# Row gathers held until the hot tables are done, with a uniform one-unit-ahead schedule for transposes and placement

A Trainium2 kernel in raw Bass, reviewed for correctness before it was run.

## The reference

~~~python
import numpy as np
import jax
import jax.numpy as jnp
def _softmax(x, axis=-1):
    return jax.nn.softmax(x, axis=axis)
def _gelu(x):
    return jax.nn.gelu(x, approximate=True)
def _silu(x):
    return jax.nn.silu(x)
def _sigmoid(x):
    return jax.nn.sigmoid(x)
def _layernorm(x, axis=-1, eps=1e-05):
    m = jnp.mean(x, axis=axis, keepdims=True)
    v = jnp.var(x, axis=axis, keepdims=True)
    return (x - m) / jnp.sqrt(v + eps)
def _scatter_add(tgt, idx, src, axis=0):
    return tgt.at[idx].add(src)
def _segment_sum(src, seg, n):
    return jax.ops.segment_sum(src, seg, n)
kernel_name = 'mk_dlrm_tower_d1_rec_r8_90fccf'
def setup_inputs(seed: int=0):
    np.random.seed(seed)
    _w = jnp.asarray
    def _rec_inputs():
        import jax
        import jax.numpy as jnp
        _tk = jax.random.key(seed)
        ids = jnp.stack([jax.random.randint(jax.random.fold_in(_tk, 200 + f), (512,), 0, v, jnp.int32) for f, v in enumerate([1250, 1000, 1250, 1250, 12500, 1250, 125000, 1000, 12500, 1250, 1250, 1250, 12500, 1000, 12500, 12500, 1000, 12500, 1250, 1000, 1250, 1000, 12500, 1000, 1250, 1000])], axis=1)
        tbl_0 = 0.05 * jax.random.normal(jax.random.fold_in(_tk, 500 + 0), (1250, 128), jnp.float32)
        tbl_1 = 0.05 * jax.random.normal(jax.random.fold_in(_tk, 500 + 1), (1000, 128), jnp.float32)
        tbl_2 = 0.05 * jax.random.normal(jax.random.fold_in(_tk, 500 + 2), (1250, 128), jnp.float32)
        tbl_3 = 0.05 * jax.random.normal(jax.random.fold_in(_tk, 500 + 3), (1250, 128), jnp.float32)
        tbl_4 = 0.05 * jax.random.normal(jax.random.fold_in(_tk, 500 + 4), (12500, 128), jnp.float32)
        tbl_5 = 0.05 * jax.random.normal(jax.random.fold_in(_tk, 500 + 5), (1250, 128), jnp.float32)
        tbl_6 = 0.05 * jax.random.normal(jax.random.fold_in(_tk, 500 + 6), (125000, 128), jnp.float32)
        tbl_7 = 0.05 * jax.random.normal(jax.random.fold_in(_tk, 500 + 7), (1000, 128), jnp.float32)
        tbl_8 = 0.05 * jax.random.normal(jax.random.fold_in(_tk, 500 + 8), (12500, 128), jnp.float32)
        tbl_9 = 0.05 * jax.random.normal(jax.random.fold_in(_tk, 500 + 9), (1250, 128), jnp.float32)
        tbl_10 = 0.05 * jax.random.normal(jax.random.fold_in(_tk, 500 + 10), (1250, 128), jnp.float32)
        tbl_11 = 0.05 * jax.random.normal(jax.random.fold_in(_tk, 500 + 11), (1250, 128), jnp.float32)
        tbl_12 = 0.05 * jax.random.normal(jax.random.fold_in(_tk, 500 + 12), (12500, 128), jnp.float32)
        tbl_13 = 0.05 * jax.random.normal(jax.random.fold_in(_tk, 500 + 13), (1000, 128), jnp.float32)
        tbl_14 = 0.05 * jax.random.normal(jax.random.fold_in(_tk, 500 + 14), (12500, 128), jnp.float32)
        tbl_15 = 0.05 * jax.random.normal(jax.random.fold_in(_tk, 500 + 15), (12500, 128), jnp.float32)
        tbl_16 = 0.05 * jax.random.normal(jax.random.fold_in(_tk, 500 + 16), (1000, 128), jnp.float32)
        tbl_17 = 0.05 * jax.random.normal(jax.random.fold_in(_tk, 500 + 17), (12500, 128), jnp.float32)
        tbl_18 = 0.05 * jax.random.normal(jax.random.fold_in(_tk, 500 + 18), (1250, 128), jnp.float32)
        tbl_19 = 0.05 * jax.random.normal(jax.random.fold_in(_tk, 500 + 19), (1000, 128), jnp.float32)
        tbl_20 = 0.05 * jax.random.normal(jax.random.fold_in(_tk, 500 + 20), (1250, 128), jnp.float32)
        tbl_21 = 0.05 * jax.random.normal(jax.random.fold_in(_tk, 500 + 21), (1000, 128), jnp.float32)
        tbl_22 = 0.05 * jax.random.normal(jax.random.fold_in(_tk, 500 + 22), (12500, 128), jnp.float32)
        tbl_23 = 0.05 * jax.random.normal(jax.random.fold_in(_tk, 500 + 23), (1000, 128), jnp.float32)
        tbl_24 = 0.05 * jax.random.normal(jax.random.fold_in(_tk, 500 + 24), (1250, 128), jnp.float32)
        tbl_25 = 0.05 * jax.random.normal(jax.random.fold_in(_tk, 500 + 25), (1000, 128), jnp.float32)
        _rk = jax.random.fold_in(_tk, 7)
        r_dense_features = -0.000520686 + 1.00062 * jax.random.normal(jax.random.fold_in(_rk, 101), (512, 128), jnp.float32)
        W_top1 = 0.0405887 * jax.random.normal(jax.random.fold_in(_tk, 801), (607, 512), jnp.float32)
        W_top2 = 0.0441942 * jax.random.normal(jax.random.fold_in(_tk, 802), (512, 256), jnp.float32)
        W_top3 = 0.0625 * jax.random.normal(jax.random.fold_in(_tk, 803), (256, 1), jnp.float32)
        b_top1 = jnp.zeros((512,), jnp.float32)
        b_top2 = jnp.zeros((256,), jnp.float32)
        return (r_dense_features, ids, tbl_0, tbl_1, tbl_2, tbl_3, tbl_4, tbl_5, tbl_6, tbl_7, tbl_8, tbl_9, tbl_10, tbl_11, tbl_12, tbl_13, tbl_14, tbl_15, tbl_16, tbl_17, tbl_18, tbl_19, tbl_20, tbl_21, tbl_22, tbl_23, tbl_24, tbl_25, W_top1, b_top1, W_top2, b_top2, W_top3)
    r_dense_features, ids, tbl_0, tbl_1, tbl_2, tbl_3, tbl_4, tbl_5, tbl_6, tbl_7, tbl_8, tbl_9, tbl_10, tbl_11, tbl_12, tbl_13, tbl_14, tbl_15, tbl_16, tbl_17, tbl_18, tbl_19, tbl_20, tbl_21, tbl_22, tbl_23, tbl_24, tbl_25, W_top1, b_top1, W_top2, b_top2, W_top3 = _rec_inputs()
    def _L0_rec_setup():
        import jax, jax.numpy as jnp
        import numpy as np
        NUM_SPARSE = 26
        EMBED_DIM = 128
        BATCH = 2048
        key = jax.random.key(seed)
        k1, k2 = jax.random.split(key)
        dense_features = jax.random.normal(k1, (BATCH, EMBED_DIM), dtype=jnp.float32)
        sparse_features = jax.random.normal(k2, (BATCH, NUM_SPARSE, EMBED_DIM), dtype=jnp.float32)
        return {'dense_features': dense_features, 'sparse_features': sparse_features}
    _L0_rec_all = _L0_rec_setup()
    _L0_rec_in = {k: v for k, v in _L0_rec_all.items() if k in ()}
    del _L0_rec_all
    return {'r_dense_features': r_dense_features, 'ids': ids, 'tbl_0': tbl_0, 'tbl_1': tbl_1, 'tbl_2': tbl_2, 'tbl_3': tbl_3, 'tbl_4': tbl_4, 'tbl_5': tbl_5, 'tbl_6': tbl_6, 'tbl_7': tbl_7, 'tbl_8': tbl_8, 'tbl_9': tbl_9, 'tbl_10': tbl_10, 'tbl_11': tbl_11, 'tbl_12': tbl_12, 'tbl_13': tbl_13, 'tbl_14': tbl_14, 'tbl_15': tbl_15, 'tbl_16': tbl_16, 'tbl_17': tbl_17, 'tbl_18': tbl_18, 'tbl_19': tbl_19, 'tbl_20': tbl_20, 'tbl_21': tbl_21, 'tbl_22': tbl_22, 'tbl_23': tbl_23, 'tbl_24': tbl_24, 'tbl_25': tbl_25, 'W_top1': W_top1, 'b_top1': b_top1, 'W_top2': W_top2, 'b_top2': b_top2, 'W_top3': W_top3}
def reference(r_dense_features, ids, tbl_0, tbl_1, tbl_2, tbl_3, tbl_4, tbl_5, tbl_6, tbl_7, tbl_8, tbl_9, tbl_10, tbl_11, tbl_12, tbl_13, tbl_14, tbl_15, tbl_16, tbl_17, tbl_18, tbl_19, tbl_20, tbl_21, tbl_22, tbl_23, tbl_24, tbl_25, W_top1, b_top1, W_top2, b_top2, W_top3):
    import jax
    import jax.numpy as jnp
    def _L0_rec_ref(dense_features, sparse_features):
        import jax, jax.numpy as jnp
        import numpy as np
        NUM_SPARSE = 26
        EMBED_DIM = 128
        BATCH = 2048
        F = NUM_SPARSE + 1
        combined = jnp.concatenate([dense_features[:, None, :], sparse_features], axis=1)
        interactions = jnp.einsum('bfd,bgd->bfg', combined, combined)
        iu, ju = jnp.triu_indices(F, k=1)
        interactions_flat = interactions[:, iu, ju]
        return jnp.concatenate([dense_features, interactions_flat], axis=1)
    e = jnp.stack([tbl_0[ids[:, 0]], tbl_1[ids[:, 1]], tbl_2[ids[:, 2]], tbl_3[ids[:, 3]], tbl_4[ids[:, 4]], tbl_5[ids[:, 5]], tbl_6[ids[:, 6]], tbl_7[ids[:, 7]], tbl_8[ids[:, 8]], tbl_9[ids[:, 9]], tbl_10[ids[:, 10]], tbl_11[ids[:, 11]], tbl_12[ids[:, 12]], tbl_13[ids[:, 13]], tbl_14[ids[:, 14]], tbl_15[ids[:, 15]], tbl_16[ids[:, 16]], tbl_17[ids[:, 17]], tbl_18[ids[:, 18]], tbl_19[ids[:, 19]], tbl_20[ids[:, 20]], tbl_21[ids[:, 21]], tbl_22[ids[:, 22]], tbl_23[ids[:, 23]], tbl_24[ids[:, 24]], tbl_25[ids[:, 25]]], axis=1)
    z = _L0_rec_ref(r_dense_features, e)
    z = z.reshape(z.shape[0], -1)
    h = jnp.concatenate([z, r_dense_features], axis=1)
    h = jnp.maximum(h @ W_top1 + b_top1, 0.0)
    h = jnp.maximum(h @ W_top2 + b_top2, 0.0)
    y = h @ W_top3
    return y
_drawn_inputs = setup_inputs
def setup_inputs(seed=0):
    import zlib
    import numpy as np
    out = dict(_drawn_inputs(seed))
    spreads = {'b_top1': (0.0, 0.1), 'b_top2': (0.0, 0.1)}
    factors = {}
    for name, (base, spread) in spreads.items():
        noise = np.random.default_rng([zlib.crc32(name.encode()), seed]).standard_normal(out[name].shape)
        drawn = base * np.exp(spread * noise) if base else spread * noise
        out[name] = jnp.asarray(drawn.astype(out[name].dtype))
    for name, factor in factors.items():
        out[name] = (out[name] * factor).astype(out[name].dtype)
    return out
~~~

## The kernel before

This version passed the check below.

~~~python
from contextlib import ExitStack
import numpy as np
import concourse.bass as bass
from concourse import mybir
F32 = mybir.dt.float32
F32R = mybir.dt.float32r
I32 = mybir.dt.int32
ALU = mybir.AluOpType
ACT = mybir.ActivationFunctionType
TABLES = 26
FEATURES = TABLES + 1
SLOTS = 32
COLUMNS = 14
PAIR_PARTS = 4
HOT = (1, 7, 13, 16, 19, 21)
GATHERED = tuple(i for i in range(TABLES) if i not in HOT)
UNIT = 32
TOGETHER = 4
GATHERS = len(GATHERED) // TOGETHER
GROUPS = (range(0, 4), range(4, GATHERS))
EARLY = (1, 2, 3, 4)
TURN_AFTER = {4: 0, 5: 1, 6: 3, 7: 5, 8: 6, 9: 8, 10: 9, 11: 10, 12: 11, 13: 12, 14: 13, 15: 14}
LAYER1_AFTER = ((0,), (1, 2), (3,), ())
LATE = {13: 1, 14: 1}
FEATURE_OF = (0, *(1 + i for i in HOT), *(1 + i for i in GATHERED))
def pair_places():
    for k in range(4):
        for g in range(SLOTS):
            for i in range(PAIR_PARTS):
                c = 4 * i + k
                if g >= FEATURES or c >= COLUMNS:
                    yield 32 * k + g, i, None, False
                elif c + 1 <= g <= c + 13:
                    yield 32 * k + g, i, (c, g), False
                elif c + 14 < FEATURES and g != c + 14:
                    yield 32 * k + g, i, (min(g, c + 14), max(g, c + 14)), True
                else:
                    yield 32 * k + g, i, None, False
def dlrm_program(nc, ids, gathered_tables, hot_ids, hot_tables, dense, w_dense, w_pairs, w2, columns,
                 late_rows, y):
    batch, dim = dense.shape
    P = 128
    tiles, units = batch // P, P // UNIT
    hidden1, hidden2 = w_pairs.shape[2], w2.shape[1]
    n1, n2 = hidden1 // P, hidden2 // P
    quads = UNIT // 4
    n_hot = len(HOT)
    hot_rows = [next(r for r in range(P, 0, -1) if table.shape[0] % r == 0) for table in hot_tables]
    hot_parts = [table.shape[0] // r for table, r in zip(hot_tables, hot_rows)]
    max_parts = max(hot_parts)
    n_groups = len(GROUPS)
    ring = 8
    hot_list = [(n, c) for n in range(n_hot) for c in range(hot_parts[n])]
    act_share = [i for i, (n, c) in enumerate(hot_list) if c % 4 == 3]
    assert GATHERS == 5 and P // UNIT == TOGETHER and hidden1 == 512 and 1 + n_hot + TOGETHER * GATHERS == FEATURES
    with ExitStack() as ctx:
        def sbuf(name, shape, dt=F32):
            return ctx.enter_context(nc.sbuf_tensor(name, shape, dt))
        def psum(name, shape):
            return ctx.enter_context(nc.psum_tensor(name, shape, F32))
        def sem(name):
            return ctx.enter_context(nc.semaphore(name))
        ids_sb = sbuf("ids_sb", [P, tiles * units + 1, GATHERS], I32)
        row_at = sbuf("row_at", [P, tiles * units, GATHERS], I32)
        rows = sbuf("rows", [P, tiles * units, GATHERS, dim])
        dense_rows = sbuf("dense_rows", [P, tiles, dim])
        whole_t = sbuf("whole_t", [P, 1 + n_hot, batch])
        features_t = sbuf("features_t", [P, P, SLOTS])
        pairs = sbuf("pairs", [P, 2, PAIR_PARTS, P])
        late_sb = sbuf("late_sb", [P, PAIR_PARTS], I32)
        w_pairs_sb = sbuf("w_pairs_sb", [P, PAIR_PARTS, hidden1])
        w_dense_sb = sbuf("w_dense_sb", [P, 2, hidden1])
        w_dense_sum = sbuf("w_dense_sum", [P, hidden1])
        w2_sb = sbuf("w2_sb", [P, n1, hidden2])
        columns_sb = sbuf("columns_sb", [P, n1 + n2 + n2])
        b1_sb, b2_sb, w3_sb = columns_sb[:, 0:n1], columns_sb[:, n1:n1 + n2], columns_sb[:, n1 + n2:n1 + 2 * n2]
        hidden1_t = sbuf("hidden1_t", [P, n1, P])
        hidden2_t = sbuf("hidden2_t", [P, 2, n2, P])
        y_row = sbuf("y_row", [1, batch])
        ident = sbuf("ident", [P, P])
        row_ids = sbuf("row_ids", [P, n_hot, max_parts])
        hot_ids_sb = sbuf("hot_ids_sb", [P, n_hot, batch], I32)
        table_sb = sbuf("table_sb", [P, n_hot, max_parts * dim])
        table_hi = sbuf("table_hi", [P, 3, max_parts * dim], F32R)
        table_lo = sbuf("table_lo", [P, 3, max_parts * dim], F32R)
        distance = sbuf("distance", [P, 2, batch])
        one_hot = sbuf("one_hot", [P, ring, batch], F32R)
        turn_ps = psum("turn_ps", [P, 3, 512])
        gram_ps = psum("gram_ps", [P, 2, quads, P])
        dense_ps = psum("dense_ps", [P, 512])
        ids_in, dense_in, rows_found = sem("ids_in"), sem("dense_in"), sem("rows_found")
        hot_in = [sem(f"hot_in{n}") for n in range(n_hot)]
        weights_in = sem("weights_in")
        w_dense_summed, start_zeroed = sem("w_dense_summed"), sem("start_zeroed")
        ident_zeroed, ident_made, row_ids_made = sem("ident_zeroed"), sem("ident_made"), sem("row_ids_made")
        hi_made, lo_made, distance_made = sem("hi_made"), sem("lo_made"), sem("distance_made")
        one_hot_dve, one_hot_act = sem("one_hot_dve"), sem("one_hot_act")
        one_hot_used, whole_made, dense_turned = sem("one_hot_used"), sem("whole_made"), sem("dense_turned")
        rows_in = [[sem(f"rows_in{at}_{n}") for n in range(n_groups)] for at in range(tiles * units)]
        turned = [sem(f"turned{n}") for n in range(n_groups)]
        placed = [sem(f"placed{n}") for n in range(n_groups)]
        whole_placed, last_placed = sem("whole_placed"), sem("last_placed")
        gram_done, pairs_plain, pairs_whole = sem("gram_done"), sem("pairs_plain"), sem("pairs_whole")
        layer1_done, layer1_out = sem("layer1_done"), sem("layer1_out")
        layer2_done, layer2_out, layer2_out_dve = sem("layer2_done"), sem("layer2_out"), sem("layer2_out_dve")
        layer3_done, y_out, y_stored = sem("layer3_done"), sem("y_out"), sem("y_stored")
        n_weight_loads = 5
        slots = features_t[:, :, :].rearrange("p b s -> p s b")
        flat_features = features_t[:, :, :].rearrange("p b s -> p (b s)")
        quad_rows = 3 * SLOTS + FEATURES
        def split_columns(n):
            c = hot_parts[n] * dim
            return [slice(0, c // 2), slice(c // 2, c)] if n == 0 else [slice(0, c)]
        def pieces_made(n):
            return sum(len(split_columns(before)) for before in range(n))
        def turned_at(u, n):
            if n == 0:
                return turn_ps[:, u % 2, :]
            return turn_ps[:, 2, u % 2 * P:u % 2 * P + P]
        def place(copy, u, n):
            slot = 1 + n_hot + TOGETHER * GROUPS[n][0]
            count = TOGETHER * len(GROUPS[n])
            b = u % units * UNIT
            copy(slots[:, slot:slot + count, b:b + UNIT],
                 turned_at(u, n).rearrange("p (s b) -> p s b", b=UNIT)).then_inc(placed[n], 1)
        def pair_block(u, j, k, first, count):
            at = FEATURES * j + first + k
            src = gram_ps[32 * j:32 * j + FEATURES, u % 2, :, at:at + 4 * (count - 1) + 1:4].rearrange("p q i -> p i q")
            b = u % units * UNIT + j
            return pairs[32 * k:32 * k + FEATURES, u // units % 2, 0:count, b:b + 4 * (quads - 1) + 1:4], src
        def turn_after(u):
            return [later for later in TURN_AFTER if TURN_AFTER[later] == u]
        def hot_bank(n):
            return gram_ps[:, n % 2, 0:4, :].rearrange("p q c -> p (q c)")
        layer1_at = [dense_ps[:, m * P:(m + 1) * P] for m in range(n1)]
        layer2_at = [dense_ps[:, m * P:(m + 1) * P] for m in range(n2)]
        layer3_at = dense_ps[0:1, n2 * P:(n2 + 1) * P]
        last_layer1_at = [*(turn_ps[:, g, 0:P] for g in range(3)), gram_ps[:, 0, 0, :]]
        last_layer2_at = [gram_ps[:, 0, 4, :], gram_ps[:, 1, 0, :]]
        last_layer3_at = gram_ps[0:1, 1, 4, :]
        y_line = y.rearrange("(o b) c -> o (b c)", o=1)
        with nc.Block() as block:
            @block.sync
            def _(sp):
                sp.dma_start(ids_sb[:, :, :], ids).then_inc(ids_in, 16)
                for n, table in enumerate(hot_tables):
                    sp.dma_start(hot_ids_sb[:, n, :], hot_ids[n:n + 1, :].broadcast_to([P, batch])).then_inc(hot_in[n], 16)
                    if n > 0:
                        sp.dma_start(table_sb[0:hot_rows[n], n, 0:hot_parts[n] * dim],
                                     table.rearrange("(p c) d -> p (c d)", c=hot_parts[n])).then_inc(hot_in[n], 16)
                sp.dma_start(late_sb[:, :], late_rows).then_inc(weights_in, 16)
                sp.dma_start(w_dense_sb[:, :, :], w_dense.rearrange("c p n -> p c n")).then_inc(weights_in, 16)
                sp.dma_start(w_pairs_sb[:, :, :], w_pairs).then_inc(weights_in, 16)
                sp.dma_start(w2_sb[:, :, :], w2.rearrange("(c p) n -> p c n", p=P)).then_inc(weights_in, 16)
                with sp.Fori(0, tiles - 2) as t:
                    sp.wait_ge(y_out, t + 1)
                    sp.dma_start(y_line[:, bass.ds(t * P, P)], y_row[0:1, bass.ds(t * P, P)]).then_inc(y_stored, 16)
                sp.wait_ge(y_out, tiles)
                sp.dma_start(y_line[:, (tiles - 2) * P:], y_row[0:1, (tiles - 2) * P:]).then_inc(y_stored, 16)
                sp.wait_ge(y_stored, 16 * (tiles - 1))
            @block.gpsimd
            def _(pool):
                nc.gpsimd.memset(ident[:, :], 0.0).then_inc(ident_zeroed, 1)
                for n in range(n_hot):
                    nc.gpsimd.iota(row_ids[:, n, 0:hot_parts[n]], pattern=[[1, hot_parts[n]]], base=0,
                                   channel_multiplier=hot_parts[n], allow_small_or_imprecise_dtypes=True).then_inc(row_ids_made, 1)
                pool.wait_ge(ident_zeroed, 1)
                nc.gpsimd.affine_select(out=ident[:, :], in_=ident[:, :], compare_op=ALU.not_equal, fill=1.0,
                                        base=0, pattern=[[-1, P]], channel_multiplier=1).then_inc(ident_made, 1)
                pool.wait_ge(rows_found, 1)
                for u in range(tiles * units):
                    for n, group in enumerate(GROUPS):
                        for m in group:
                            pool.indirect_dma_start(rows[:, u, m, :], None, gathered_tables,
                                                    bass.IndirectOffsetOnAxis(ap=row_at[:, u, m:m + 1], axis=0)
                                                    ).then_inc(rows_in[u][n], 16)
            @block.scalar
            def _(act):
                act.dma_start(table_sb[0:hot_rows[0], 0, 0:hot_parts[0] * dim],
                              hot_tables[0].rearrange("(p c) d -> p (c d)", c=hot_parts[0])).then_inc(hot_in[0], 16)
                act.dma_start(dense_rows[:, :, :], dense.rearrange("(t p) d -> p t d", p=P)).then_inc(dense_in, 16)
                act.dma_start(columns_sb[:, :], columns).then_inc(weights_in, 16)
                def place_small(u):
                    if u >= units:
                        act.wait_ge(gram_done, u - units + 1)
                    act.wait_ge(turned[1], u + 1)
                    place(act.copy, u, 1)
                def one_hot_part(i):
                    n, c = hot_list[i]
                    r = hot_rows[n]
                    at = act_share.index(i)
                    if at >= 2:
                        act.wait_ge(one_hot_act, at - 1)
                    nc.scalar.activation(distance[0:r, at % 2, :], hot_ids_sb[0:r, n, :], ACT.Abs, scale=-1.0,
                                         bias=row_ids[0:r, n, c:c + 1]).then_inc(distance_made, 1)
                    if i >= ring:
                        act.wait_ge(one_hot_used, i - ring + 1)
                    act.wait_ge(distance_made, at + 1)
                    nc.scalar.activation(one_hot[0:r, i % ring, :], distance[0:r, at % 2, :], ACT.Relu, scale=-1.0,
                                         bias=1.0).then_inc(one_hot_act, 1)
                def high_part(n):
                    act.wait_ge(hot_in[n], 32)
                    if n >= 3:
                        act.wait_ge(one_hot_used, sum(hot_parts[:n - 2]))
                    r = hot_rows[n]
                    for own in split_columns(n):
                        nc.scalar.activation(table_hi[0:r, n % 3, own], table_sb[0:r, n, own], ACT.Copy).then_inc(hi_made, 1)
                def copy_whole(n):
                    act.wait_ge(one_hot_used, sum(hot_parts[:n + 1]))
                    if n == n_hot - 1:
                        act.copy(features_t[:, :, n_hot], hot_bank(n)[:, 0:P]).then_inc(last_placed, 1)
                    nc.scalar.activation(whole_t[:, n + 1, :], hot_bank(n), ACT.Copy).then_inc(whole_made, 1)
                high_part(0)
                act.wait_ge(dense_turned, 1)
                nc.scalar.activation(whole_t[:, 0, :], turn_ps[:, 0, :], ACT.Copy).then_inc(whole_made, 1)
                high_part(1)
                act.wait_ge(row_ids_made, n_hot)
                for n in range(n_hot):
                    share = [i for i in act_share if hot_list[i][0] == n]
                    one_hot_part(share[0])
                    if n >= 1:
                        copy_whole(n - 1)
                    if n + 2 < n_hot:
                        high_part(n + 2)
                    for i in share[1:]:
                        one_hot_part(i)
                    if n - 1 in EARLY:
                        act.wait_ge(start_zeroed, 1)
                        place_small(EARLY.index(n - 1))
                copy_whole(n_hot - 1)
                act.wait_ge(weights_in, 16 * n_weight_loads)
                def plain_pairs(u):
                    act.wait_ge(gram_done, u + 1)
                    for j in range(4):
                        for k in range(4):
                            last = act.copy(*pair_block(u, j, k, 0, len(range(k, COLUMNS, 4))))
                        last.then_inc(pairs_plain, 1)
                def layer1_relu(t, at):
                    for m in range(n1):
                        if t < tiles - 1:
                            act.wait_ge(layer1_done, (t + 1) * n1)
                        else:
                            act.wait_ge(layer1_done, t * n1 + m + 1)
                        nc.scalar.activation(hidden1_t[:, m, :], at[m], ACT.Relu, bias=b1_sb[:, m:m + 1]).then_inc(layer1_out, 1)
                def layer2_relu(t, at, parts=range(n2)):
                    act.wait_ge(layer2_done, t + 1)
                    for m in parts:
                        nc.scalar.activation(hidden2_t[:, t % 2, m, :], at[m], ACT.Relu, bias=b2_sb[:, m:m + 1]).then_inc(layer2_out, 1)
                def results(t, at):
                    act.wait_ge(layer3_done, t + 1)
                    nc.scalar.activation(y_row[0:1, t * P:(t + 1) * P], at, ACT.Copy).then_inc(y_out, 1)
                for u in range(tiles * units):
                    t, v = u // units, u % units
                    if t >= 2 and v == 0:
                        results(t - 2, layer3_at)
                    for later in turn_after(u):
                        if later == u + 1 and u not in LATE:
                            place_small(later)
                    plain_pairs(u)
                    for later in turn_after(u):
                        if later > u + 1 or u in LATE:
                            place_small(later)
                    if t >= 1 and n1 - 1 in LAYER1_AFTER[v]:
                        layer1_relu(t - 1, layer1_at)
                    if t >= 1 and v == units - 1:
                        layer2_relu(t - 1, layer2_at)
                layer1_relu(tiles - 1, last_layer1_at)
                layer2_relu(tiles - 1, last_layer2_at, range(n2 - 1))
                results(tiles - 2, layer3_at)
                results(tiles - 1, last_layer3_at)
            @block.vector
            def _(dve):
                nc.vector.memset(features_t[:, :, FEATURES:SLOTS], 0.0).then_inc(start_zeroed, 1)
                nc.vector.memset(pairs[:, :, :, :], 0.0).then_inc(start_zeroed, 1)
                dve.wait_ge(ids_in, 16)
                starts = ids_sb[:, tiles * units:, :].broadcast_to([P, tiles * units, GATHERS])
                nc.vector.tensor_tensor(row_at[:, :, :], ids_sb[:, 0:tiles * units, :], starts, ALU.add).then_inc(rows_found, 1)
                dve.wait_ge(row_ids_made, n_hot)
                def place_whole(u):
                    dve.wait_ge(gram_done, u + 1 - units + 1)
                    b, ring_b = u * UNIT, u % units * UNIT
                    nc.vector.tensor_copy(slots[:, 0:1 + n_hot, ring_b:ring_b + 2 * UNIT],
                                          whole_t[:, :, b:b + 2 * UNIT]).then_inc(whole_placed, 1)
                def place_large(u):
                    if u >= units:
                        dve.wait_ge(gram_done, u - units + 1)
                    dve.wait_ge(turned[0], u + 1)
                    place(nc.vector.tensor_copy, u, 0)
                def low_part(n):
                    r = hot_rows[n]
                    for piece, own in enumerate(split_columns(n)):
                        dve.wait_ge(hi_made, pieces_made(n) + piece + 1)
                        nc.vector.tensor_tensor(table_lo[0:r, n % 3, own], table_sb[0:r, n, own],
                                                table_hi[0:r, n % 3, own].bitcast(F32), ALU.subtract).then_inc(lo_made, 1)
                low_part(0)
                for i, (n, c) in enumerate(hot_list):
                    r = hot_rows[n]
                    if c == 0:
                        dve.wait_ge(hot_in[n], 32)
                    if i not in act_share:
                        if i >= ring:
                            dve.wait_ge(one_hot_used, i - ring + 1)
                        nc.vector.tensor_scalar(one_hot[0:r, i % ring, :], hot_ids_sb[0:r, n, :], row_ids[0:r, n, c:c + 1],
                                                None, ALU.is_equal).then_inc(one_hot_dve, 1)
                    if c == 1 and n + 1 < n_hot:
                        low_part(n + 1)
                    if c == 4 and n - 1 in EARLY:
                        dve.wait_ge(start_zeroed, 1)
                        place_large(EARLY.index(n - 1))
                dve.wait_ge(weights_in, 16 * n_weight_loads)
                nc.vector.tensor_tensor(w_dense_sum[:, :], w_dense_sb[:, 0, :], w_dense_sb[:, 1, :], ALU.add).then_inc(w_dense_summed, 1)
                dve.wait_ge(whole_made, n_hot)
                nc.vector.tensor_copy(slots[:, 0:n_hot, :], whole_t[:, 0:n_hot, 0:P]).then_inc(whole_placed, 1)
                dve.wait_ge(whole_made, 1 + n_hot)
                def late_pairs(u):
                    for j in range(4):
                        dve.wait_ge(pairs_plain, u * 4 + j + 1)
                        for k in range(4):
                            count = len(range(k, FEATURES - COLUMNS, 4))
                            dst, src = pair_block(u, j, k, COLUMNS, count)
                            late = late_sb[32 * k:32 * k + FEATURES, 0:count].rearrange("p (i o) -> p i o", o=1)
                            last = nc.vector.copy_predicated(dst, late.broadcast_to([FEATURES, count, quads]), src)
                    last.then_inc(pairs_whole, 1)
                for u in range(tiles * units):
                    for later in turn_after(u):
                        if later == u + 1:
                            place_large(later)
                    late_pairs(u)
                    for later in turn_after(u):
                        if later > u + 1:
                            place_large(later)
                    if u % 2 == 1 and u + 3 < tiles * units:
                        place_whole(u + 3)
                dve.wait_ge(layer2_done, tiles)
                nc.vector.tensor_scalar(hidden2_t[:, (tiles - 1) % 2, n2 - 1, :], last_layer2_at[n2 - 1], b2_sb[:, n2 - 1:n2], 0.0,
                                        ALU.add, ALU.max).then_inc(layer2_out_dve, 1)
            @block.tensor
            def _(pe):
                def transpose_group(u, n):
                    group = GROUPS[n]
                    if n == 0 and u >= 2:
                        pe.wait_ge(placed[0], u - 1)
                    if n == 1 and u >= 1:
                        pe.wait_ge(placed[1], u)
                    pe.wait_ge(rows_in[u][n], 16 * len(group))
                    for m in group:
                        at = (m - group[0]) * P
                        last = nc.tensor.transpose(turned_at(u, n)[:, at:at + P], rows[:, u, m, :], ident[:, :])
                    last.then_inc(turned[n], 1)
                def transpose_unit(u):
                    for n in range(n_groups):
                        transpose_group(u, n)
                def products(u):
                    if u < units:
                        pe.wait_ge(whole_placed, 1)
                        pe.wait_ge(last_placed, 1)
                    else:
                        pe.wait_ge(whole_placed, 1 + (u - units) // 2 + 1)
                    for n in range(n_groups):
                        pe.wait_ge(placed[n], u + 1)
                    if u < 2:
                        pe.wait_ge(whole_made, n_hot + u)
                    else:
                        pe.wait_ge(pairs_whole, u - 1)
                    for q in range(quads):
                        b = u % units * UNIT + q * 4
                        last = nc.tensor.matmul(gram_ps[0:quad_rows, u % 2, q, 0:4 * FEATURES],
                                                flat_features[:, b * SLOTS:b * SLOTS + quad_rows],
                                                features_t[:, b:b + 4, 0:FEATURES], start=True, stop=True)
                    last.then_inc(gram_done, 1)
                def layer1_dense(t, m, at):
                    nc.tensor.matmul(at[m], w_dense_sum[:, m * P:(m + 1) * P], whole_t[:, 0, t * P:(t + 1) * P], start=True, stop=False)
                def layer1_pairs(t, m, at):
                    pe.wait_ge(pairs_whole, (t + 1) * units)
                    for i in range(PAIR_PARTS):
                        last = nc.tensor.matmul(at[m], w_pairs_sb[:, i, m * P:(m + 1) * P], pairs[:, t % 2, i, :],
                                                start=False, stop=(i == PAIR_PARTS - 1))
                    last.then_inc(layer1_done, 1)
                def layer2(t, at):
                    pe.wait_ge(layer1_out, (t + 1) * n1)
                    for m in range(n2):
                        for i in range(n1):
                            last = nc.tensor.matmul(at[m], w2_sb[:, i, m * P:(m + 1) * P],
                                                    hidden1_t[:, i, :], start=(i == 0), stop=(i == n1 - 1))
                    last.then_inc(layer2_done, 1)
                def layer3(t, at, of_act=n2):
                    pe.wait_ge(layer2_out, t * n2 + of_act)
                    for i in range(n2):
                        last = nc.tensor.matmul(at, w3_sb[:, i:i + 1], hidden2_t[:, t % 2, i, :], start=(i == 0), stop=(i == n2 - 1))
                    last.then_inc(layer3_done, 1)
                pe.wait_ge(ident_made, 1)
                pe.wait_ge(dense_in, 16)
                for t in range(tiles):
                    last = nc.tensor.transpose(turn_ps[:, 0, t * P:(t + 1) * P], dense_rows[:, t, :], ident[:, :])
                last.then_inc(dense_turned, 1)
                for i, (n, c) in enumerate(hot_list):
                    r = hot_rows[n]
                    if c == 0 and n >= 2:
                        pe.wait_ge(whole_made, n)
                    if c == 0:
                        pe.wait_ge(lo_made, pieces_made(n) + 1)
                    if n == 0 and c == hot_parts[0] // 2:
                        pe.wait_ge(lo_made, 2)
                    if i in act_share:
                        pe.wait_ge(one_hot_act, act_share.index(i) + 1)
                    else:
                        pe.wait_ge(one_hot_dve, i + 1 - len([a for a in act_share if a < i]))
                    nc.tensor.matmul(hot_bank(n), table_hi[0:r, n % 3, c * dim:(c + 1) * dim],
                                     one_hot[0:r, i % ring, :], start=(c == 0), stop=False)
                    nc.tensor.matmul(hot_bank(n), table_lo[0:r, n % 3, c * dim:(c + 1) * dim],
                                     one_hot[0:r, i % ring, :], start=False, stop=(c == hot_parts[n] - 1)).then_inc(one_hot_used, 1)
                    if c == hot_parts[n] - 1 and n in EARLY:
                        if n == EARLY[0]:
                            pe.wait_ge(whole_made, 1)
                        transpose_unit(EARLY.index(n))
                pe.wait_ge(w_dense_summed, 1)
                for u in range(tiles * units):
                    t, v = u // units, u % units
                    products(u)
                    if t >= 2 and v == 0:
                        layer3(t - 2, layer3_at)
                    if u not in LATE:
                        for later in turn_after(u):
                            transpose_unit(later)
                    if t >= 1:
                        if t >= 2 and v == 0:
                            pe.wait_ge(y_out, t - 1)
                        for i, m in enumerate(LAYER1_AFTER[v]):
                            if i == LATE.get(u):
                                transpose_group(u + 1, 0)
                            layer1_dense(t - 1, m, layer1_at)
                            layer1_pairs(t - 1, m, layer1_at)
                    if u in LATE:
                        if LATE[u] == len(LAYER1_AFTER[v]):
                            transpose_group(u + 1, 0)
                        transpose_group(u + 1, 1)
                    if u == tiles * units - 2:
                        layer1_dense(tiles - 1, 0, last_layer1_at)
                    if t >= 1 and v == units - 1:
                        layer2(t - 1, layer2_at)
                pe.wait_ge(pairs_whole, tiles * units - 1)
                for m in range(1, n1):
                    layer1_dense(tiles - 1, m, last_layer1_at)
                for m in range(n1):
                    layer1_pairs(tiles - 1, m, last_layer1_at)
                for i in range(n1):
                    pe.wait_ge(layer1_out, (tiles - 1) * n1 + i + 1)
                    for m in range(n2):
                        last = nc.tensor.matmul(last_layer2_at[m], w2_sb[:, i, m * P:(m + 1) * P],
                                                hidden1_t[:, i, :], start=(i == 0), stop=(i == n1 - 1))
                last.then_inc(layer2_done, 1)
                layer3(tiles - 2, layer3_at)
                pe.wait_ge(layer2_out_dve, 1)
                layer3(tiles - 1, last_layer3_at, of_act=n2 - 1)
def kernel(**inputs):
    import numpy as _np
    import concourse.bacc as _bacc
    from concourse import mybir as _mybir
    from concourse.bass_utils import run_bass_kernel_spmd as _run
    nc = _bacc.Bacc("TRN2", target_bir_lowering=False, num_devices=1)
    arrays = {}
    def give(name, a):
        a = _np.ascontiguousarray(a)
        arrays[f"in_{name}"] = a
        return nc.dram_tensor(f"in_{name}", a.shape, _mybir.dt.from_np(a.dtype), kind="ExternalInput").ap()
    w1 = _np.asarray(inputs["W_top1"])
    dim = inputs["r_dense_features"].shape[1]
    pair_row = {}
    for a in range(FEATURES):
        for b in range(a + 1, FEATURES):
            pair_row[a, b] = dim + len(pair_row)
    w_pairs = _np.zeros((128, PAIR_PARTS, w1.shape[1]), w1.dtype)
    late_rows = _np.zeros((128, PAIR_PARTS), _np.int32)
    for p, i, pair, late in pair_places():
        if pair is not None:
            w_pairs[p, i] = w1[pair_row[tuple(sorted(FEATURE_OF[s] for s in pair))]]
            late_rows[p, i] = late
    w_dense = _np.stack([w1[:dim], w1[dim + len(pair_row):]])
    columns = _np.concatenate([_np.asarray(inputs[n]).reshape(-1, 128).T for n in ("b_top1", "b_top2", "W_top3")], axis=1)
    tables = [_np.asarray(inputs[f"tbl_{i}"]) for i in range(TABLES)]
    ids = _np.asarray(inputs["ids"])
    gather_ids = ids[:, list(GATHERED)].reshape(-1, UNIT, GATHERS, TOGETHER).transpose(3, 1, 0, 2).reshape(128, -1, GATHERS)
    starts = _np.cumsum([0] + [tables[i].shape[0] for i in GATHERED])[:-1].astype(_np.int32)
    table_starts = _np.repeat(starts.reshape(GATHERS, TOGETHER).T, UNIT, axis=0)
    args = [
        give("ids", _np.concatenate([gather_ids, table_starts[:, None]], axis=1)),
        give("gathered_tables", _np.concatenate([tables[i] for i in GATHERED])),
        give("hot_ids", ids.T[list(HOT)]),
        [give(f"tbl_{i}", tables[i]) for i in HOT],
        give("dense", inputs["r_dense_features"]),
        give("w_dense", w_dense),
        give("w_pairs", w_pairs),
        give("w2", inputs["W_top2"]),
        give("columns", columns),
        give("late_rows", late_rows),
    ]
    y = nc.dram_tensor("y", (inputs["ids"].shape[0], 1), _mybir.dt.float32, kind="ExternalOutput").ap()
    dlrm_program(nc, *args, y)
    r = _run(nc, [arrays], core_ids=[0])
    return r.results[0]["y"]
~~~

## The change

The change separates the one-hot phase from the gather phase: GpSimd starts the indirect gathers only once all hot-table results are in `whole_t`, and no gathered unit is transposed or placed during the hot loop. Unit 0 is transposed and placed just before the main loop. Every later unit u is handled after the products of u - 1, using the existing `TURN_AFTER` and `LATE` machinery, so that group 0 goes among the layer-1 matmuls and group 1 after them. `features_t` and the PSUM banks are used as before.

~~~diff
--- before.py
+++ after.py
@@ -17,12 +17,11 @@
 UNIT = 32
 TOGETHER = 4
 GATHERS = len(GATHERED) // TOGETHER
 GROUPS = (range(0, 4), range(4, GATHERS))
-EARLY = (1, 2, 3, 4)
-TURN_AFTER = {4: 0, 5: 1, 6: 3, 7: 5, 8: 6, 9: 8, 10: 9, 11: 10, 12: 11, 13: 12, 14: 13, 15: 14}
+TURN_AFTER = {u: u - 1 for u in range(1, 16)}
 LAYER1_AFTER = ((0,), (1, 2), (3,), ())
-LATE = {13: 1, 14: 1}
+LATE = {u: 1 for u in range(15)}
 FEATURE_OF = (0, *(1 + i for i in HOT), *(1 + i for i in GATHERED))
 def pair_places():
     for k in range(4):
         for g in range(SLOTS):
@@ -167,8 +166,9 @@
                 pool.wait_ge(ident_zeroed, 1)
                 nc.gpsimd.affine_select(out=ident[:, :], in_=ident[:, :], compare_op=ALU.not_equal, fill=1.0,
                                         base=0, pattern=[[-1, P]], channel_multiplier=1).then_inc(ident_made, 1)
                 pool.wait_ge(rows_found, 1)
+                pool.wait_ge(whole_made, 1 + n_hot)
                 for u in range(tiles * units):
                     for n, group in enumerate(GROUPS):
                         for m in group:
                             pool.indirect_dma_start(rows[:, u, m, :], None, gathered_tables,
@@ -223,12 +223,11 @@
                     if n + 2 < n_hot:
                         high_part(n + 2)
                     for i in share[1:]:
                         one_hot_part(i)
-                    if n - 1 in EARLY:
-                        act.wait_ge(start_zeroed, 1)
-                        place_small(EARLY.index(n - 1))
                 copy_whole(n_hot - 1)
+                act.wait_ge(start_zeroed, 1)
+                place_small(0)
                 act.wait_ge(weights_in, 16 * n_weight_loads)
                 def plain_pairs(u):
                     act.wait_ge(gram_done, u + 1)
                     for j in range(4):
@@ -303,16 +302,15 @@
                         nc.vector.tensor_scalar(one_hot[0:r, i % ring, :], hot_ids_sb[0:r, n, :], row_ids[0:r, n, c:c + 1],
                                                 None, ALU.is_equal).then_inc(one_hot_dve, 1)
                     if c == 1 and n + 1 < n_hot:
                         low_part(n + 1)
-                    if c == 4 and n - 1 in EARLY:
-                        dve.wait_ge(start_zeroed, 1)
-                        place_large(EARLY.index(n - 1))
                 dve.wait_ge(weights_in, 16 * n_weight_loads)
                 nc.vector.tensor_tensor(w_dense_sum[:, :], w_dense_sb[:, 0, :], w_dense_sb[:, 1, :], ALU.add).then_inc(w_dense_summed, 1)
                 dve.wait_ge(whole_made, n_hot)
+                dve.wait_ge(start_zeroed, 1)
                 nc.vector.tensor_copy(slots[:, 0:n_hot, :], whole_t[:, 0:n_hot, 0:P]).then_inc(whole_placed, 1)
                 dve.wait_ge(whole_made, 1 + n_hot)
+                place_large(0)
                 def late_pairs(u):
                     for j in range(4):
                         dve.wait_ge(pairs_plain, u * 4 + j + 1)
                         for k in range(4):
@@ -408,13 +406,11 @@
                     nc.tensor.matmul(hot_bank(n), table_hi[0:r, n % 3, c * dim:(c + 1) * dim],
                                      one_hot[0:r, i % ring, :], start=(c == 0), stop=False)
                     nc.tensor.matmul(hot_bank(n), table_lo[0:r, n % 3, c * dim:(c + 1) * dim],
                                      one_hot[0:r, i % ring, :], start=False, stop=(c == hot_parts[n] - 1)).then_inc(one_hot_used, 1)
-                    if c == hot_parts[n] - 1 and n in EARLY:
-                        if n == EARLY[0]:
-                            pe.wait_ge(whole_made, 1)
-                        transpose_unit(EARLY.index(n))
+                pe.wait_ge(whole_made, 1)
                 pe.wait_ge(w_dense_summed, 1)
+                transpose_unit(0)
                 for u in range(tiles * units):
                     t, v = u // units, u % units
                     products(u)
                     if t >= 2 and v == 0:
~~~

## The check

The check is the build for the chip, then a run in the instruction-level simulator with its race detector on. The run must end, and the outputs must be finite and agree with the reference within bounds. The ways it can end:

A. it passes
B. a data race: two accesses to the same memory (SBUF, PSUM or DRAM) that nothing orders, a PSUM bank conflict among them
C. a semaphore race: a wait that different increments can meet, or an increment or clear that is not ordered with a wait and can change what the wait sees
D. deadlock or hang: instructions wait on each other for ever, whether the build finds the cycle, the simulator stops, or the run times out
E. NaN or inf turns up in an output or on the way
F. wrong values: finite, but they differ from the reference by more than the check allows
G. a read of memory that was never written or still holds another tile's data, or an access out of bounds
H. the build refuses the kernel: no space, an operand or instruction that the hardware rules do not allow, or a check of the builder such as low-precision accumulation
I. the chip stops the program with an error

## The review, before the run

Sizes: 4 tiles, 4 units per tile, 16 units, 5 gathers in groups of 4 and 1. There are 6 hot tables of 125 rows by 8 parts, so 48 one-hot steps.

**Hot phase and the new gather wait.** `pool.wait_ge(whole_made, 1 + n_hot)` needs 7. ACT gives 1 for dense and 6 from `copy_whole`. The last needs `one_hot_used` at 48, and the PE hot loop no longer contains any transpose that needs gathered rows. There is no cycle, and only ACT increments `whole_made`.

**Unit 0.**
- PE waits for `whole_made` 1 before it overwrites `turn_ps[:, 0, :]`, so ACT's dense read is finished.
- `place_large(0)` waits for `turned[0]` 1 and `place_small(0)` for `turned[1]` 1.
- `products(0)` needs `placed` 1 in both groups and `whole_made` 6 for the bank of hot table 4. `products(1)` needs 7 for the bank of table 5.
- Safe.

**Zeroing.** ACT now writes `features_t[:, :, n_hot]` before its own `start_zeroed` wait. The slots are disjoint from the memset's 27 to 31. The memset also precedes the one-hot work on VectorE, which reaches ACT through `one_hot_dve`, PE and `one_hot_used`. The `pairs` memset precedes ACT's writes through `whole_placed`, `placed[0]` and `gram_done`. Safe.

**PSUM.** Group 0 alternates banks 0 and 1 of `turn_ps`, guarded by `placed[0] >= u - 1`. Group 1 shares bank 2, guarded by `placed[1] >= u`. No collision found. Shapes, dtypes, weights and numerics are untouched.

**Transpose schedule in the PE loop (least trust).** `LATE` now maps every u from 0 to 14 to 1, so `if u not in LATE` never issues a transpose. Group 0 of unit u + 1 has two possible sites:
- inside the layer-1 loop, `if i == LATE.get(u)`, reached only when `t >= 1` and only if index 1 exists;
- afterwards, `if LATE[u] == len(LAYER1_AFTER[v])`.

`LAYER1_AFTER` has lengths 1, 2, 1, 0. Group 1 is always issued.

| u | v | inside loop | after loop | group 0 of u + 1 |
|---|---|---|---|---|
| 0 | 0 | skipped, t = 0 | 1 == 1 | issued |
| 1 | 1 | skipped, t = 0 | 1 != 2 | never |
| 2 | 2 | skipped, t = 0 | 1 == 1 | issued |
| 3 | 3 | skipped, t = 0 | 1 != 0 | never |
| 5 | 1 | i = 1 | 1 != 2 | issued |
| 7, 11 | 3 | empty tuple | 1 != 0 | never |

The old `LATE = {13: 1, 14: 1}` named only a v = 1 unit with t = 3 and a v = 2 unit. Both work, so the missing cases were never exercised.

Following the counts at u = 1:
- Units 0 and 1 have raised `turned[0]` to 2. PE issues only `transpose_group(2, 1)`, which raises `turned[1]` to 3.
- VectorE enters u = 1 and calls `place_large(2)`, which waits `dve.wait_ge(turned[0], u + 1)`, that is 3. It stops with `placed[0]` at 2, before `late_pairs(1)`.
- PE enters `products(2)` and waits `pe.wait_ge(placed[n], u + 1)` with n = 0, that is 3. It stops. The next group-0 transpose in its program is behind this wait.
- ACT finishes `plain_pairs(1)` and `place_small(2)`, then waits for `gram_done` 3.
- SP waits for `y_out` 1.

No engine left running can raise `turned[0]`. PE and VectorE wait on each other for ever. This happens before any output is stored, so no wrong value can appear first. Adding the t = 0 case alone would still leave unit 4 without group 0 at u = 3.

Before that point the race detector sees only accesses ordered as above, and the build has no new operand to refuse.

Chances: A 1%, B 2%, C 1%, D 94%, E 0%, F 1%, G 1%, H 0%, I 0%.

Forecast: D.

## The result

The version deadlocked.

~~~text
DeadlockException: Deadlock detected!
simulate(): machine quiescent with 29 timeline(s) still parked — deadlock:
  core 0 I-1495: parked on SemWait { wait: SyncWait { sync_type: semaphore, id: 157, ant_name: Some("placed0"), wait_mode: sem_ge_imm, wait_value: Some(3), wait_reg: None }, receive_overhead_ns: 12 }
  core 0 I-1925: parked on SemWait { wait: SyncWait { sync_type: semaphore, id: 96, ant_name: Some("barrier_Pool_Activation_PE_DVE_SP_gather"), wait_mode: sem_ge_imm, wait_value: Some(4), wait_reg: None }, receive_overhead_ns: 8 }
  core 0 I-1928: parked on SemWait { wait: SyncWait { sync_type: semaphore, id: 170, ant_name: Some("y_out"), wait_mode: sem_ge_reg, wait_value: None, wait_reg: Some("SP_tmp_73") }, receive_overhead_ns: 0 }
  core 0 I-479: parked on SemWait { wait: SyncWait { sync_type: semaphore, id: 161, ant_name: Some("gram_done"), wait_mode: sem_ge_imm, wait_value: Some(3), wait_reg: None }, receive_overhead_ns: 8 }
  core 0 I-480: parked on DeviceAcquire { device: Engine { engine: Activation, component: WAIT_STAGE }, role: OTHER, parts: DeviceParts { mask: 65535, mode: 0 } }
  core 0 I-481: parked on DeviceAcquire { device: Engine { engine: Activation, component: WAIT_STAGE }, role: OTHER, parts: DeviceParts { mask: 65535, mode: 0 } }
  core 0 I-482: parked on DeviceAcquire { device: Engine { engine: Activation, component: WAIT_STAGE }, role: OTHER, parts: DeviceParts { mask: 65535, mode: 0 } }
  core 0 I-483: parked on DeviceAcquire { device: Engine { engine: Activation, component: WAIT_STAGE }, role: OTHER, parts: DeviceParts { mask: 65535, mode: 0 } }
  core 0 I-484: parked on DeviceAcquire { device: Engine { engine: Activation, component: WAIT_STAGE }, role: OTHER, parts: DeviceParts { mask: 65535, mode: 0 } }
  core 0 I-485: parked on DeviceAcquire { device: Engine { engine: Activation, component: WAIT_STAGE }, role: OTHER, parts: DeviceParts { mask: 65535, mode: 0 } }
  core 0 I-486: parked on DeviceAcquire { device: Engine { engine: Activation, component: WAIT_STAGE }, role: OTHER, parts: DeviceParts { mask: 65535, mode: 0 } }
  core 0 I-487: parked on DeviceAcquire { device: Engine { engine: Activation, component: WAIT_STAGE }, role: OTHER, parts: DeviceParts { mask: 65535, mode: 0 } }
  core 0 I-491: parked on DeviceAcquire { device: Engine { engine: Activation, component: ISSUE_QUEUE }, role: OTHER, parts: DeviceParts { mask: 65535, mode: 0 } }
  core 0 I-929: parked on SemWait { wait: SyncWait { sync_type: semaphore, id: 155, ant_name
~~~

## The repair

A later version passed the same check. Against the failing version:

~~~diff
--- before.py
+++ after.py
@@ -20,7 +20,6 @@
 GROUPS = (range(0, 4), range(4, GATHERS))
 TURN_AFTER = {u: u - 1 for u in range(1, 16)}
 LAYER1_AFTER = ((0,), (1, 2), (3,), ())
-LATE = {u: 1 for u in range(15)}
 FEATURE_OF = (0, *(1 + i for i in HOT), *(1 + i for i in GATHERED))
 def pair_places():
     for k in range(4):
@@ -252,13 +251,9 @@
                     t, v = u // units, u % units
                     if t >= 2 and v == 0:
                         results(t - 2, layer3_at)
-                    for later in turn_after(u):
-                        if later == u + 1 and u not in LATE:
-                            place_small(later)
                     plain_pairs(u)
                     for later in turn_after(u):
-                        if later > u + 1 or u in LATE:
-                            place_small(later)
+                        place_small(later)
                     if t >= 1 and n1 - 1 in LAYER1_AFTER[v]:
                         layer1_relu(t - 1, layer1_at)
                     if t >= 1 and v == units - 1:
@@ -320,13 +315,9 @@
                             last = nc.vector.copy_predicated(dst, late.broadcast_to([FEATURES, count, quads]), src)
                     last.then_inc(pairs_whole, 1)
                 for u in range(tiles * units):
-                    for later in turn_after(u):
-                        if later == u + 1:
-                            place_large(later)
                     late_pairs(u)
                     for later in turn_after(u):
-                        if later > u + 1:
-                            place_large(later)
+                        place_large(later)
                     if u % 2 == 1 and u + 3 < tiles * units:
                         place_whole(u + 3)
                 dve.wait_ge(layer2_done, tiles)
@@ -415,27 +406,18 @@
                     products(u)
                     if t >= 2 and v == 0:
                         layer3(t - 2, layer3_at)
-                    if u not in LATE:
-                        for later in turn_after(u):
-                            transpose_unit(later)
                     if t >= 1:
                         if t >= 2 and v == 0:
                             pe.wait_ge(y_out, t - 1)
-                        for i, m in enumerate(LAYER1_AFTER[v]):
-                            if i == LATE.get(u):
-                                transpose_group(u + 1, 0)
+                        for m in LAYER1_AFTER[v]:
                             layer1_dense(t - 1, m, layer1_at)
                             layer1_pairs(t - 1, m, layer1_at)
-                    if u in LATE:
-                        if LATE[u] == len(LAYER1_AFTER[v]):
-                            transpose_group(u + 1, 0)
-                        transpose_group(u + 1, 1)
-                    if u == tiles * units - 2:
-                        layer1_dense(tiles - 1, 0, last_layer1_at)
+                    for later in turn_after(u):
+                        transpose_unit(later)
                     if t >= 1 and v == units - 1:
                         layer2(t - 1, layer2_at)
                 pe.wait_ge(pairs_whole, tiles * units - 1)
-                for m in range(1, n1):
+                for m in range(n1):
                     layer1_dense(tiles - 1, m, last_layer1_at)
                 for m in range(n1):
                     layer1_pairs(tiles - 1, m, last_layer1_at)
~~~

## Which parts matter

Each of these was run through the same check:

- only the part of the repair at lines 255 to 261 (from `for later in turn_after(u):`) of the failing version: deadlocked, as before
- only the part of the repair at lines 323 to 329 (from `for later in turn_after(u):`) of the failing version: deadlocked, as before
- only the part of the repair at lines 418 to 420 (from `if u not in LATE:`) of the failing version: deadlocked, as before
- only the part of the repair at lines 438 to 438 (from `for m in range(1, n1):`) of the failing version: deadlocked, as before
- the repair without its part at lines 23 to 23 (from `LATE = {u: 1 for u in range(15)}`) of the failing version: passed the check
- the repair without its part at lines 323 to 329 (from `for later in turn_after(u):`) of the failing version: passed the check

## Why

**The fault.** `LATE = {u: 1 for u in range(15)}` sends units 0 to 14 through a path in the PE loop that does not serve all of them. For these units `if u not in LATE:` is false, so `transpose_unit(later)` never runs. Trip u = 15 has no later unit to turn.

Group 0 of unit u + 1 is then left with two sites. The first is `if i == LATE.get(u):`, inside the layer-1 loop under `if t >= 1:`. It needs a tuple with an index 1. The second is `if LATE[u] == len(LAYER1_AFTER[v]):`, which needs a tuple of length 1.

The lengths of `LAYER1_AFTER` are 1, 2, 1, 0. At u = 1 the tile is t = 0, so the first site is skipped, and 1 != 2 skips the second. At u = 3, 7 and 11 the tuple is empty, so neither site fires. Units 2, 4, 8 and 12 never get their group-0 transposes, while `transpose_group(u + 1, 1)` is always issued.

**How the machine stops.**
- By the end of trip u = 0, PE has issued group 0 for units 0 and 1, which brings `turned[0]` to 2. In trip u = 1 it issues only group 1 of unit 2.
- VectorE in trip u = 1 calls `place_large(2)` ahead of `late_pairs(1)`. It waits for `turned[0]` to reach 3, with `placed[0]` at 2.
- PE opens trip u = 2 with `products(2)` and waits for `placed[0]` to reach 3. Its next group-0 transpose comes after this wait in its program.
- VectorE's only increment that could free PE comes after its own wait. The two hold each other.
- ACT finishes `place_small(2)` and enters `plain_pairs(2)`, which needs `gram_done` 3.

The tool prints the PE wait (`placed0`, value 3), the ACT wait (`gram_done`, value 3) and SP's wait on `y_out`. The last printed line breaks off after `id: 155`. The semaphores are declared in order and `placed0` is 157, so 155 is `turned0`, which fits VectorE's wait. Its value is cut off.

**What cures it.** In the PE loop the repair drops both sites and puts `for later in turn_after(u):` / `transpose_unit(later)` after the layer-1 work. Each unit from 1 to 15 then gets both groups once. With unit 0 that makes 16 increments of `turned[0]`, which matches 16 calls of `place_large`. This is a cure, since the missing instructions now exist. That part was not run alone, so its role rests on reading and on the runs around it.

**What the runs say of the other parts.**
- Lines 255 to 261 alone, 323 to 329 alone and 418 to 420 alone each deadlocked as before. The first leaves ACT's order as it was, since with this `LATE` every `place_small(u + 1)` already came after `plain_pairs(u)`. The second moves VectorE's placement behind `late_pairs`. The third deletes a branch that turned no unit.
- Line 438 alone also deadlocked; PE never reaches it. It accompanies the removal of the early `layer1_dense(tiles - 1, 0, last_layer1_at)`. Without it, the repaired loop would leave m = 0 with no dense product and no `start=True` (not run).
- The repair without line 23 passed. The dictionary does no harm once no engine's code consults it.
- The repair without lines 323 to 329 passed. VectorE's order, placement before `late_pairs`, was not the fault.

The GpSimd wait on `whole_made`, the removal of `EARLY`, the new `start_zeroed` waits and the new `TURN_AFTER` all stay in the version that passed, so they are cleared.

**Not settled.** Two smaller repairs look sufficient by reading, both not run. One goes back to `LATE = {13: 1, 14: 1}` with the new `TURN_AFTER`. The other keeps the early dense product and changes only the transpose sites. The printed message also shows only part of the 29 parked timelines.

## On a chip

It would hang a chip too: the increments that PE and VectorE wait for are never reached by any engine, whatever the timing. That follows from the code, and the Trainium skill's page "Debugging Trainium Hangs" lists an unsatisfiable set of semaphore waits among the causes of a kernel hang.

## The review in hindsight

The review named the cause and the letter. The deciding step was the table that evaluated both group-0 sites against the lengths of `LAYER1_AFTER` for chosen units, instead of trusting a path that had worked for `{13: 1, 14: 1}`. From it came "1 != 2 | never" at u = 1, and the counts then gave `placed[0]` 3 for PE and `gram_done` 3 for ACT, both of which the tool printed.

Its remark that adding the t = 0 case alone would leave unit 4 without group 0 at u = 3 agrees with the code; no run tested it. It also closed the new GpSimd wait, unit 0's placement and the zeroing as safe. Those lines are unchanged in the version that passed. No real flaw shows.

## What to carry to other kernels

When a table that listed a few special trips is widened to all trips, evaluate every condition that reads it for every trip, including the first tile and the empty tuples. Count the producer's increments over the whole loop against the consumer's calls: here PE's program raises `turned[0]` 12 times in all, for 16 calls of `place_large`. A branch such as `if u not in LATE` that becomes dead may have been the only one that covered the general case. Moving the consumer did not help here, as the lone run of VectorE's part showed; the missing producer instruction has to be issued.
